# A change to a kernel

A Trainium2 kernel in raw Bass for eight cores. Each change is traced through the code before it is run; then its result is given, and at the end why.

## The inputs

From the reference program:

~~~python
kernel_name = 'mk_vit_tower_postln_d1_tok_img768_r4_0d0924'
~~~

The reference program's inputs, by name, type and shape, before any split over the cores:

~~~text
x: float32 [64, 3, 96, 96]
L0_tok_w: float32 [192, 3, 16, 16]
L0_tok_b: float32 [192]
L0_attn_ln_w: float32 [192]
L0_attn_ln_b: float32 [192]
L0_attn_mf_in_w: float32 [768, 192]
L0_attn_mf_conv_w: float32 [384, 4]
L0_attn_mf_conv_b: float32 [384]
L0_attn_mf_xproj_w: float32 [44, 384]
L0_attn_mf_dt_w: float32 [384, 12]
L0_attn_mf_dt_b: float32 [384]
L0_attn_mf_A_log: float32 [384, 16]
L0_attn_mf_D: float32 [384]
L0_attn_mf_out_w: float32 [192, 384]
L0_attn_mb_in_w: float32 [768, 192]
L0_attn_mb_conv_w: float32 [384, 4]
L0_attn_mb_conv_b: float32 [384]
L0_attn_mb_xproj_w: float32 [44, 384]
L0_attn_mb_dt_w: float32 [384, 12]
L0_attn_mb_dt_b: float32 [384]
L0_attn_mb_A_log: float32 [384, 16]
L0_attn_mb_D: float32 [384]
L0_attn_mb_out_w: float32 [192, 384]
L0_attn_proj_w: float32 [192, 384]
L0_attn_proj_b: float32 [192]
L0_ffn_phi: float32 [192, 64, 1]
L0_ffn_scale: float32 [1]
L0_ffn_w1: float32 [64, 192, 768]
L0_ffn_b1: float32 [64, 768]
L0_ffn_w2: float32 [64, 768, 192]
L0_ffn_b2: float32 [64, 192]
~~~

## The kernel

This version passes the check below. Parts that the changes do not touch are left out, as marked.

~~~python
import concourse.bass as bass
from concourse import mybir
from contextlib import ExitStack
F32, BF16 = mybir.dt.float32, mybir.dt.bfloat16
ALU = mybir.AluOpType
ACT = mybir.ActivationFunctionType
AX = mybir.AxisListType
CORES = 8
ALL_IMAGES, COLORS, SIDE, PATCH = 64, 3, 96, 16
GRID = SIDE // PATCH
M = GRID * GRID
IMAGES = ALL_IMAGES // CORES
T = IMAGES * M
PIXELS = COLORS * PATCH * PATCH
KC = PIXELS // 128
PIECE_TOKENS = (T, 252, 504, 504, 504, 252)
PIECES, PIECE = len(PIECE_TOKENS), max(PIECE_TOKENS)
PIECE_AT = [KC * sum(PIECE_TOKENS[:p]) for p in range(PIECES + 1)]
assert PIECE_AT[-1] == CORES * KC * T
REST_RING = 3
HALVES = 2
D = 192
DH = D // 2
DI = 2 * D
CH = DI // 128
W = CH * T
HALF = W // 2
C_ROWS, DECAYS, FLOWS = 3, 3, 4
NS, DR = 16, 12
BC = 2 * NS
SPLIT = 3 * BC
XD = SPLIT + DR
BLK = 2 * M
NBLK = T // BLK
EXPERTS, HID = 64, 768
HC = HID // 128
PAIRS = EXPERTS // 2
FOURS = EXPERTS // 4
W1_COLS = 3 * HID
W2_COLS = 2 * HC * D
PAIR_COLS = W1_COLS + W2_COLS
# ... lines 42 to 49 stand in the diff
BANK = 512
PACK128 = {"conv_w": 2 * CH * 4, "conv_b": 2 * CH, "dt_b": 2 * CH, "d_skip": 2 * CH, "a_log": 2 * CH * NS}
PACK96 = {"in_wT": 4 * 2 * DI, "phi": 2 * EXPERTS, "ln_w": 2, "ln_b": 2}
PACKOUT = {"out_w": 4 * DI, "proj_wT": 4 * D}
class Tally:
    def __init__(self, sem):
        self.sem, self.n = sem, 0
    def add(self, instruction):
        instruction.then_inc(self.sem, 1)
        self.n += 1
        return self.n
    def settle(self, engine, instruction):
        engine.wait_ge(self.sem, self.add(instruction))
def allocate(nc, stack, buffers, shapes, dtype=F32):
    for name, shape in shapes.items():
        buffers[name] = stack.enter_context(nc.sbuf_tensor(name, shape, dtype))[:]
def semaphores(nc, stack, names):
    return [stack.enter_context(nc.semaphore(name)) for name in names.split()]
def bank(mem, k, cols=BANK, rows=128, off=0):
    return mem.psum[0:rows, k * BANK + off:k * BANK + off + cols]
def two_banks(mem, k, cols, rows=128):
    return mem.psum[0:rows, k * BANK:(k + 2) * BANK].rearrange("p (a t) -> p a t", a=2)[:, :, 0:cols]
def parts(packed, layout):
    out, at = {}, 0
    for name, cols in layout.items():
# ... lines 75 to 77 left out
def row_stats(nc, mem, ve, rows_of, made=None, first=1):
# ... lines 79 to 81 left out
        last = nc.vector.bn_stats(mem.stats[:, i, :], rows_of(i))
    return last
def layernorm_scale(nc, mem, ve, chain, var_ready):
    for i in range(NBLK):
        last = nc.vector.bn_aggr(mem.moments[:, i, :], mem.stats[:, i, :])
    chain.settle(ve, last)
    nc.vector.tensor_scalar(mem.rstd, mem.moments[:, :, 1], 1e-5, None, ALU.add).then_inc(var_ready, 1)
def normalise(nc, mem, ve, chain, rows_in, rows_out, std_ready, count, normed):
    ve.wait_ge(std_ready, count)
    chain.settle(ve, nc.vector.reciprocal(mem.rstd, mem.rstd))
    for i in range(NBLK):
        step = nc.vector.tensor_scalar(rows_out(i), rows_in(i), mem.moments[:, i, 0:1], mem.rstd[:, i:i + 1],
                                       ALU.subtract, ALU.mult)
        if i % 2 == 1:
            step.then_inc(normed, 1)
def upper_halves(tile):
    return tile.bitcast(BF16).rearrange("p (n h) -> p n h", h=2)[:, :, 1]
def hold_clock(nc, mem, k, count):
    for _ in range(count):
        nc.tensor.transpose(bank(mem, k, 128), mem.ident, mem.ident)
def load_w1(engine, mem, w, pair, loaded):
    slot = pair % W1_SLOTS
    engine.dma_start(mem.w1_slots[slot], w["experts"][pair][:, 0:W1_COLS]).then_inc(loaded.w1[slot], 16)
# ... lines 105 to 110 stand in the diff
def patch_stage(nc, mem, w, loaded):
    with ExitStack() as stack:
        (w_loaded, row_loaded, ident_steps, prep, turned_w, kept_w, ws_made, ws_kept, rest_made, low_made, acc_made, sized, reduced, own_used, chain_sem, spread, top, quantised, var_ready, std_ready, normed, cols_made,
         cols_kept, mixed, mix_kept, squared, phi_sums, phi_root, a_exp) = semaphores(
            nc, stack, " ".join("p_" + x for x in (
# ... lines 116 to 118 left out
        x_loaded = semaphores(nc, stack, " ".join(f"p_x_loaded{p}" for p in range(PIECES)))
        tok_loaded = semaphores(nc, stack, "p_tok_loaded0 p_tok_loaded1")
# ... lines 121 to 127 left out
        def chunk_cols(p, half=None):
            step = KC // HALVES
            return slice(0, KC * tokens(p)) if half is None else slice(half * step * tokens(p), (half + 1) * step * tokens(p))
        def high(p, half=None):
            return upper_halves(mem.x[p][:, chunk_cols(p, half)])
        def rest(p, half=None):
            return mem.x_rest[p % REST_RING][:, chunk_cols(p, half)]
        def middle(p, half=None):
            return upper_halves(rest(p, half))
        def low(p, half=None):
# ... lines 138 to 140 left out
        def features(p):
            at = 2 + 2 * ((p - 1) % 3)
# ... lines 143 to 146 left out
        with nc.Block() as block:
            @block.sync
            def _(sp):
# ... lines 150 to 154 left out
                for p in range(1, PIECES):
                    cols = slice(PIECE_AT[p] - PIECE_AT[1], PIECE_AT[p + 1] - PIECE_AT[1])
# ... lines 157 to 160 left out
            def _(pool):
                step = Tally(ident_steps)
# ... lines 163 to 175 left out
            def _(act):
# ... lines 177 to 188 left out
                for p in range(1, PIECES):
# ... lines 190 to 192 left out
                    for k, (of, to) in enumerate(zip(features(p), sizes(p))):
                        step = nc.scalar.activation(to, of, ACT.Abs, bias=mem.tok_ab[:, k:k + 1], scale=mem.wq_scale[:, k:k + 1])
# ... lines 195 to 211 left out
            def _(ve):
                chain = Tally(chain_sem)
                def split(p):
                    ve.wait_ge(x_loaded[p], 16)
                    if p >= REST_RING:
                        ve.wait_ge(acc_made, p - REST_RING + 1)
                    for half in range(HALVES):
                        raw = mem.x[p][:, chunk_cols(p, half)]
                        nc.vector.tensor_tensor(rest(p, half), raw, high(p, half), ALU.subtract).then_inc(rest_made, 1)
                    for half in range(HALVES):
                        ve.wait_ge(rest_made, HALVES * p + half + 1)
                        nc.vector.tensor_tensor(low(p, half), rest(p, half), middle(p, half), ALU.subtract).then_inc(low_made, 1)
                def own_features():
                    ve.wait_ge(acc_made, 1)
                    ve.wait_ge(ws_kept, 1)
                    for k in range(2):
                        at = chain.add(nc.vector.tensor_tensor(mem.h[:, 2 * k:2 * k + 2, :], token_rows(k),
# ... lines 229 to 239 left out
                for half in range(2):
                    raw, peak, scale, inverse = mem.tok_raw[:, half], *(x[:, half:half + 1] for x in (mem.wq_max, mem.wq_scale, mem.wq_inv))
# ... lines 242 to 279 left out
            def _(pe):
# ... lines 281 to 305 left out
                def own_tokens(x, kind):
                    for kc in range(KC):
                        for i in range(NBLK):
                            last = nc.tensor.matmul(token_rows(i // 2)[:, i % 2], x[:, kc, i * BLK:(i + 1) * BLK], mem.tok_wT[:, kc, :],
                                                    start=kind == 0 and kc == 0 and i % 2 == 0, stop=kind == 2 and kc == KC - 1,
                                                    skip_group_check=True)
# ... lines 312 to 361 left out
Y_BANK, B_BANK, C_BANK, IN_BANK = (0, 6), 2, 3, 4
# ... lines 363 to 372 left out
def mixer_stage(nc, mem, w, loaded):
    with ExitStack() as stack:
# ... lines 375 to 390 left out
        def chunk(tile, c):
            return tile[:, c * T:(c + 1) * T]
# ... lines 393 to 406 left out
        def half(tile, a):
            return tile[:, a * HALF:(a + 1) * HALF]
# ... lines 409 to 419 left out
        with nc.Block() as block:
            @block.sync
            def _(sp):
                for pair in range(EARLY):
                    load_pair(sp, mem, w, pair, loaded)
                load_w1(sp, mem, w, SLOTS, loaded)
                sp.wait_ge(lazy_made, len(LAZY))
                for pair in range(EARLY, EARLY + MIDDLE):
# ... lines 428 to 433 stand in the diff
                    if kind in "uz":
                        col = (c + (CH if kind == "z" else 0)) * 128
                        for part in range(2):
                            at = (2 * d + part) * 2 * DI + col
                            last = nc.tensor.matmul(out, mem.in_wT[:, at:at + 128], mem.hT[:, part, :], start=part == 0, stop=part == 1)
                    elif kind == "xd":
                        pe.wait_ge(silu_done, (d + 1) * CH)
                        for k in range(CH):
                            at = (d * CH + k) * XD
# ... lines 443 to 457 left out
                def spread_b(u):
                    d, n = divmod(u, NS)
                    pe.wait_ge(split_ready, d + 1)
                    if u >= 1:
                        pe.wait_ge(in_made, u)
# ... lines 463 to 481 left out
                def add_y(u):
                    d, n = divmod(u, NS)
                    pe.wait_ge(z_made, u + 1)
                    for a in range(2):
                        last = nc.tensor.matmul(bank(mem, Y_BANK[d] + a, HALF), mem.ident, half(flow(u), a), start=n == 0, stop=n == NS - 1,
                                                skip_group_check=True)
                        if n == NS - 1:
                            last.then_inc(y_whole, 1)
                    if n < NS - 1:
                        last.then_inc(y_added, 1)
                def add_chunk(u):
# ... lines 493 to 495 left out
                    else:
                        pe.wait_ge(gated, 2 + c)
                    for k in range(CH):
# ... lines 499 to 503 left out
                        for a in range(2):
                            low, high = max(c * T, a * HALF), min((c + 1) * T, (a + 1) * HALF)
                            if low < high:
                                at = k * T - c * T
                                last = nc.tensor.matmul(bank(mem, Y_BANK[1] + a, high - low, 128, low - a * HALF), mem.ident,
                                                        flow(u)[:, at + low:at + high], start=False, stop=c == a + 1 and k == CH - 1, skip_group_check=True)
# ... lines 510 to 516 stand in the diff
                def out_product(d, c, i):
                    pe.wait_ge(gated, 3 + c if d == 1 else 1 if c == 0 else 2)
                    step = nc.tensor.matmul(out_psum(i), mem.gated[d][:, c * T + i * BLK:c * T + (i + 1) * BLK],
                                            mem.mix_wT[:, d, c, :], start=False,
                                            stop=d == 1 and c == CH - 1, skip_group_check=True)
# ... lines 522 to 568 left out
                for c in range(1, CH):
                    for i in range(NBLK):
                        step = out_product(1, c, i)
# ... lines 572 to 574 left out
            def _(act):
                def start_conv(d, c):
                    act.wait_ge(made, job("u", d, c) + 1)
                    nc.scalar.activation(chunk(mem.u[d], c), bank(mem, job_bank("u", d, c), T), ACT.Identity,
                                         bias=mem.conv_b[:, d * CH + c:d * CH + c + 1],
                                         scale=mem.conv_w[:, (d * CH + c) * 4 + 3:(d * CH + c) * 4 + 4]).then_inc(conv_started, 1)
                def silu_channel(d, c):
                    act.wait_ge(conv_done, d * CH + c + 1)
                    nc.scalar.activation(chunk(mem.u[d], c), chunk(mem.u[d], c), ACT.Silu).then_inc(silu_done, 1)
                def silu_gate(d, c):
                    if (d, c) == (0, 0):
                        act.wait_ge(made, job("z", 0, 0) + 1)
                        nc.scalar.activation(chunk(mem.gate[0], 0), bank(mem, job_bank("z", 0, 0), T), ACT.Silu).then_inc(act_freed, 1)
                    else:
                        act.wait_ge(lazy_made, lazy("z", d, c) + 1)
                        nc.scalar.activation(chunk(mem.gate[d], c), lazy_bank("z", d, c), ACT.Silu).then_inc(lazy_freed, 1)
                def keep_z(c):
                    act.wait_ge(lazy_made, lazy("z", 1, c) + 1)
                    act.wait_ge(less_error, 1)
                    nc.scalar.activation(chunk(mem.gate[1], c), lazy_bank("z", 1, c), ACT.Copy).then_inc(lazy_freed, 1)
                def silu_kept():
                    act.wait_ge(lazy_freed, len(LAZY))
                    nc.scalar.activation(mem.gate[1], mem.gate[1], ACT.Silu).then_inc(gate1_ready, 1)
                def keep_xd(d):
# ... lines 599 to 602 left out
                        act.wait_ge(lazy_made, lazy("xd", 1, 0) + 1)
                        xd_psum = lazy_bank("xd", 1, 0)[0:XD]
                    nc.scalar.activation(mem.xd[d][SPLIT:XD], xd_psum[SPLIT:XD], ACT.Copy).then_inc(xd_kept, 1)
                    nc.scalar.activation(mem.split[d], xd_psum[0:SPLIT], ACT.Copy).then_inc(high_kept, 1)
                    if d == 1:
# ... lines 608 to 614 stand in the diff
                    nc.scalar.activation(chunk(t_exp[0], c), bank(mem, job_bank("dt", 0, c), T), ACT.Abs,
                                         bias=mem.dt_b[:, c:c + 1]).then_inc(act_freed, 1)
                def size_and_rest(c):
                    act.wait_ge(lazy_made, lazy("dt", 1, c) + 1)
                    dt_psum, bias = lazy_bank("dt", 1, c), mem.dt_b[:, CH + c:CH + c + 1]
                    nc.scalar.activation(chunk(t_exp[1], c), dt_psum, ACT.Abs, bias=bias).then_inc(sized, 1)
                    nc.scalar.activation(chunk(mem.dt[1], c), dt_psum, ACT.Relu, bias=bias).then_inc(lazy_freed, 1)
                def exp_sizes(d):
# ... lines 623 to 626 left out
                    nc.scalar.activation(t_exp[d], t_exp[d], ACT.Exp, scale=-1.0).then_inc(exp_done, 1)
# ... lines 628 to 633 left out
                def decay(u):
# ... lines 635 to 641 left out
                    for k in range(CH):
                        c, state = (k, n) if u < WHOLE_UNITS else (u - WHOLE_UNITS, WHOLE_UNITS - NS + k)
                        at = (d * CH + c) * NS + state
# ... lines 645 to 771 left out
            def _(ve):
                chain, tap = Tally(ve_chain), Tally(tap_chain)
                def taps(d):
                    tap_at = [0] * CH
                    for c, k in ((0, 1), (0, 2), (1, 1), (0, 3), (1, 2), (2, 1), (1, 3), (2, 2), (2, 3)):
# ... lines 777 to 782 left out
                        at = (d * CH + c) * 4 + 3 - k
                        step = nc.vector.scalar_tensor_tensor(tile[:, :, now], raw[:, :, then], mem.conv_w[:, at:at + 1],
# ... lines 785 to 791 left out
                def split_rest():
                    ve.wait_ge(high_kept, 1)
                    nc.vector.tensor_tensor(mem.xd[0][0:SPLIT], bank(mem, job_bank("xd", 0, 0), T, SPLIT), mem.split[0],
                                            ALU.subtract).then_inc(ve_freed, 1)
                def rest_of_size(c):
                    ve.wait_ge(act_freed, freed(job("dt", 0, c), "a"))
                    nc.vector.tensor_scalar(chunk(mem.dt[0], c), bank(mem, job_bank("dt", 0, c), T), mem.dt_b[:, c:c + 1], 0.0,
                                            ALU.add, ALU.max).then_inc(ve_freed, 1)
                def steps():
                    ve.wait_ge(exp_done, 1)
                    nc.vector.tensor_scalar(t_one[0], t_exp[0], 1.0, None, ALU.add).then_inc(one_made, 1)
# ... lines 803 to 807 left out
                    nc.vector.tensor_tensor(mem.dt[0], mem.dt[0], t_log[0], ALU.add).then_inc(dt0_ready, 1)
                    ve.wait_ge(split_ready, 1)
                    ve.wait_ge(dt0_ready, 1)
                    nc.vector.tensor_tensor(mem.dtu[0], mem.dt[0], mem.u[0], ALU.mult).then_inc(dtu0_ready, 1)
                def state_in(u):
# ... lines 813 to 817 left out
                    ve.wait_ge(b_made, min(u, WHOLE_UNITS) + 1)
                    if u < WHOLE_UNITS:
                        source, row = chunks(mem.dtu[d]), bank(mem, B_BANK, T).unsqueeze(1).broadcast_to([128, CH, T])
                    else:
                        source, row = chunk(mem.dtu[1], u - WHOLE_UNITS).unsqueeze(1).broadcast_to([128, CH, T]), chunks(last_rows())
                    nc.vector.tensor_tensor(chunks(in_psum()), source, row, ALU.mult).then_inc(in_made, 1)
                def scan(u):
                    ve.wait_ge(in_made, u + 1)
                    ve.wait_ge(decayed, u + 1)
                    if u >= FLOWS:
                        d, n = divmod(flow_before(u), NS)
                        if n == NS - 1:
                            ve.wait_ge(y_whole, 2)
                        else:
                            ve.wait_ge(y_added, flow_before(u) + 1 - d)
                    order = slice(None, None, 1) if u < NS else slice(W - 1, None, -1)
                    tile = flow(u)
                    nc.vector.tensor_tensor_scan(tile[:, order], mem.decay[u % DECAYS][:, order], in_psum()[:, order], 0.0,
                                                 ALU.mult, ALU.add).then_inc(scanned, 1)
                def gate(a):
                    ve.wait_ge(y_whole, a + 1)
                    ve.wait_ge(lazy_freed, lazy("z", 0, CH - 1) + 1)
                    nc.vector.tensor_tensor(half(mem.gated[0], a), bank(mem, Y_BANK[0] + a, HALF), half(mem.gate[0], a), ALU.mult).then_inc(gated, 1)
                def gate_chunk(c):
                    ve.wait_ge(y_whole, 2 + c + 1)
                    ve.wait_ge(gate1_ready, 1)
                    if c == 1:
                        tail = HALF - T
                        y = mem.psum[:, Y_BANK[1] * BANK + T:Y_BANK[1] * BANK + T + 2 * (BANK - T)].rearrange("p (a t) -> p a t", a=2)[:, :, 0:tail]
                        gate, out = (chunk(x[1], c).rearrange("p (a t) -> p a t", a=2) for x in (mem.gate, mem.gated))
                    else:
                        y = bank(mem, Y_BANK[1] + c // 2, T, 128, 0 if c == 0 else 2 * T - HALF)
                        gate, out = chunk(mem.gate[1], c), chunk(mem.gated[1], c)
                    nc.vector.tensor_tensor(out, y, gate, ALU.mult).then_inc(gated, 1)
# ... lines 852 to 867 left out
                for k in range(1, CH):
                    tile = chunk(flow(UNITS - 1), k)
                    nc.vector.tensor_tensor(tile, tile, chunk(mem.last_c, k), ALU.mult).then_inc(last_z_made, 1)
# ... lines 871 to 875 left out
C_TURNED_BANK = 7
def lay_wide(nc, mem, pairs):
    wide = bank(mem, 2, NBLK * 2 * EXPERTS).rearrange("p (a e i n) -> p e n a i", a=NBLK, e=2, i=2)
    for e in range(2):
        last = nc.vector.tensor_copy(mem.xs[:, pairs, 2 * e, e * IMAGES:(e + 1) * IMAGES].rearrange("p n (a i) -> p n a i", i=2), wide[:, e, pairs])
    return last
def lay_narrow(nc, mem, pairs):
    narrow = bank(mem, 3, NBLK * EXPERTS).rearrange("p (a i n) -> p n a i", a=NBLK, i=2)
    for e in range(2):
        half = slice(e * 64, (e + 1) * 64)
# ... lines 886 to 912 stand in the diff
                step.settle(pool, nc.gpsimd.memset(mem.mask[:, 0:1], 0.0))
                step.settle(pool, nc.gpsimd.memset(mem.mask[0:M, 0:1], 1.0))
                step.settle(pool, nc.gpsimd.tensor_scalar(mem.mask[:, 1:2], mem.mask[:, 0:1], -1.0, 1.0, ALU.mult, ALU.add))
                step.settle(pool, nc.gpsimd.memset(mem.owner4, 0.0))
# ... lines 917 to 922 left out
            def _(ve):
                chain = Tally(chain_sem)
                layernorm_scale(nc, mem, ve, chain, var_ready)
                ve.wait_ge(std_ready, 1)
                chain.settle(ve, nc.vector.scalar_tensor_tensor(mem.norm, mem.rstd, 1e-12, mem.norm, ALU.mult, ALU.max))
                chain.settle(ve, nc.vector.reciprocal(mem.norm, mem.norm))
                for i in range(NBLK):
                    nc.vector.tensor_scalar(mem.xn[:, i, :], sums(mem, i), mem.moments[:, i, 0:1], mem.norm[:, i:i + 1],
                                            ALU.subtract, ALU.mult).then_inc(xn_ready, 1)
# ... lines 932 to 935 left out
                last.then_inc(normed, 1)
                lT = lT_psum.rearrange("p (b t) -> p b t", t=M)
                eT = mem.eT.rearrange("p (b t) -> p b t", t=M)
                over_tokens = mem.tok_stat.unsqueeze(2).broadcast_to([EXPERTS, IMAGES, M])
                over_slots = mem.slot_stat.unsqueeze(2).broadcast_to([BLK, NBLK, EXPERTS])
                ve.wait_ge(l_made, 1)
# ... lines 942 to 964 stand in the diff
                nc.scalar.activation(mem.norm, mem.moments[:, :, 1], ACT.Sqrt, scale=float(D))
                nc.scalar.activation(mem.rstd, mem.rstd, ACT.Sqrt).then_inc(std_ready, 1)
                for half in range(2):
                    act.wait_ge(xn_turned, half + 1)
# ... lines 969 to 979 stand in the diff
                for half in range(2):
                    for i in range(NBLK):
                        pe.wait_ge(xn_ready, i + 1)
                        last = nc.tensor.transpose(turn_psum[half][:, i * BLK:(i + 1) * BLK], mem.xn[:, i, half * DH:(half + 1) * DH],
# ... lines 984 to 994 left out
                last.then_inc(lc_made, 1)
                pe.wait_ge(normed, 1)
                for i in range(NBLK):
                    nc.tensor.matmul(sums(mem, i), mem.ident[0:BLK, 0:BLK], mem.h2[:, i, :], start=i % 2 == 0, stop=False, skip_group_check=True)
# ... lines 999 to 1009 stand in the diff
                        last = nc.tensor.matmul(bank(mem, 3, EXPERTS, 128, i * EXPERTS)[e * 64:(e + 1) * 64], mem.xn[:, i, 128:D],
                                                both[:, e * EXPERTS:(e + 1) * EXPERTS], start=True, stop=True)
# ... lines 1012 to 1034 stand in the diff
                    load_w2(sp, mem, w, pair, loaded)
                    if pair + ahead < PAIRS:
                        first_weights(pair + ahead)
                sp.wait_ge(down_made, (PAIRS - 1 - SLOTS) // 2 + 1)
                cut = 2 * (HC - LAST_CHUNKS) * D
                for cols, arrived in ((slice(0, cut), loaded.w2), (slice(cut, W2_COLS), loaded.rest)):
                    for pair in (PAIRS - 2, PAIRS - 1):
                        sp.dma_start(mem.w2_slots[pair % SLOTS][:, cols], w["experts"][pair][:, W1_COLS:][:, cols]).then_inc(arrived[pair % SLOTS], 16)
                sp.wait_ge(normed, 2)
                sp.dma_start(out[0:2].rearrange("a p m -> p a m"), mem.h2[:, 0:2, :]).then_inc(sent, 16)
                sp.wait_ge(sent, 32)
            @block.tensor
# ... lines 1047 to 1071 stand in the diff
                        pick = mem.ident[0:EXPERTS, 4 * g + e:4 * g + e + 1].broadcast_to([EXPERTS, 32])
                        last = nc.tensor.matmul(bank(mem, SHARE_BANK, T)[32 * e:32 * (e + 1)], pick, mem.cT, start=True, stop=True)
                    last.then_inc(share_made, 1)
                def turn(g):
                    pe.wait_ge(copied, g + 1)
                    if g >= 1:
                        pe.wait_ge(biased, 4 * g)
# ... lines 1079 to 1088 stand in the diff
                        down_chunks(g, range(HC)).then_inc(down_made, 1)
                    else:
                        down_chunks(g, range(HC - LAST_CHUNKS))
                def down_rest():
                    g = FOURS - 1
                    for pair in (2 * g, 2 * g + 1):
                        pe.wait_ge(loaded.rest[pair % SLOTS], 16)
                    down_chunks(g, range(HC - LAST_CHUNKS, HC)).then_inc(down_made, 1)
                def down_chunks(g, chunks):
                    for c in chunks:
                        for e in range(4):
                            at = (2 * c + e % 2) * D
# ... lines 1101 to 1103 left out
                def join(g):
                    pe.wait_ge(ys_kept, g + 1)
                    pe.wait_ge(share_kept, g + 1)
                    for i in range(NBLK):
                        last = nc.tensor.matmul(sums(mem, i), mem.share[:, i * BLK:(i + 1) * BLK], mem.ys, start=False,
                                                stop=g == FOURS - 1, skip_group_check=True)
                        if i % 2 == 1:
                            last.then_inc(summed, 1)
                def bias():
# ... lines 1113 to 1119 stand in the diff
                    if g == 1:
                        bias()
                    if g >= 1:
                        down(g - 1)
                        join(g - 1)
# ... lines 1125 to 1142 left out
            def _(act):
                def gelu(g):
                    act.wait_ge(biased, 4 * g + 4)
                    if g >= 1:
                        act.wait_ge(down_made, g)
                    nc.scalar.activation(mem.hidden, mem.biased, ACT.Gelu).then_inc(hidden_ready, 1)
                def keep_ys(g):
                    act.wait_ge(down_made, g + 1)
# ... lines 1151 to 1158 stand in the diff
                    if g + 1 < FOURS:
                        gelu(g + 1)
                act.wait_ge(var_ready, 1)
                nc.scalar.activation(mem.rstd, mem.rstd, ACT.Sqrt).then_inc(std_ready, 1)
                act.wait_ge(shift_ready, 1)
                for i in range(2, NBLK):
                    nc.scalar.activation(mem.h2[:, i, :], sums(mem, i), ACT.Identity, bias=mem.norm[:, i:i + 1],
                                         scale=mem.rstd[:, i:i + 1]).then_inc(last_normed, 1)
                act.wait_ge(last_normed, NBLK - 2)
                nc.scalar.dma_start(out[2:NBLK].rearrange("a p m -> p a m"), mem.h2[:, 2:NBLK, :]).then_inc(sent, 16)
            @block.vector
# ... lines 1170 to 1176 stand in the diff
                def add_bias(g):
                    ve.wait_ge(turned, g + 1)
                    if g >= 1:
                        ve.wait_ge(hidden_ready, g)
                    for hh in range(2):
                        for a in range(2):
# ... lines 1183 to 1185 left out
                            nc.vector.tensor_tensor(dst.rearrange("p t (e b) -> p t e b", e=2), src.rearrange("p t (e b) -> p t e b", e=2),
                                                    b1.unsqueeze(3).broadcast_to([128, 3, 2, IMAGES]), ALU.add).then_inc(biased, 1)
                def keep_share(g):
                    ve.wait_ge(share_made, g + 1)
                    if g >= 1:
# ... lines 1191 to 1197 stand in the diff
                    add_bias(g)
                    if g == FOURS - 2:
                        copy_up(FOURS - 1)
                    keep_share(g)
                chain.settle(ve, row_stats(nc, mem, ve, lambda i: sums(mem, i), summed, 2 * FOURS - 1))
                layernorm_scale(nc, mem, ve, chain, var_ready)
                ve.wait_ge(std_ready, 1)
                chain.settle(ve, nc.vector.reciprocal(mem.rstd, mem.rstd))
                nc.vector.scalar_tensor_tensor(mem.norm, mem.moments[:, :, 0], -1.0, mem.rstd, ALU.mult, ALU.mult).then_inc(shift_ready, 1)
                for i in range(2):
                    nc.vector.tensor_scalar(mem.h2[:, i, :], sums(mem, i), mem.moments[:, i, 0:1], mem.rstd[:, i:i + 1],
                                            ALU.subtract, ALU.mult).then_inc(normed, 1)
def build(nc, w, out):
    buffers = {}
    with ExitStack() as stack:
        buffers["psum"] = stack.enter_context(nc.psum_tensor("psum", [128, 8 * BANK], F32))[:]
# ... lines 1214 to 1226 left out
        slots = [early[:, s * PAIR_COLS:(s + 1) * PAIR_COLS] for s in range(EARLY)]
        with ExitStack() as prelude:
            allocate(nc, prelude, buffers, {"pack96": [DH, sum(PACK96.values())], "dt_wT": [XD, 2 * DI], "hT": [DH, 2, T]})
            buffers |= parts(buffers["pack96"], PACK96)
# ... lines 1231 to 1238 stand in the diff
        buffers |= parts(buffers["pack128"], PACK128)
        buffers["xproj_wT"] = buffers["dtu1"][:, 0:2 * CH * XD]
        with ExitStack() as before:
            allocate(nc, before, buffers, {
                "tok_raw": [128, 2, PIXELS], "packout": [DH, sum(PACKOUT.values())], "ones": [128, 128], "tok_ab": [128, 2],
                "wq_max": [128, 2], "wq_scale": [128, 2], "wq_inv": [128, 2], "f_max": [128, 2, PIECES - 1], "f_size0": [128, 3 * PIECE // 2],
                "f_size1": [128, 3 * PIECE // 2], "one_max": [128, 1], "own_peak": [BLK, 1], "top_max": [1, 1], "q_scale": [BLK, 1], "q_inv": [BLK, 1],
                "ws_row": [BLK, D], "b_row": [BLK, D], "h": [BLK, NBLK, D], "hn": [BLK, NBLK, D], "proj_bias": [BLK, D],
                "phi_sq": [DH, 2 * EXPERTS], "phi_n2": [DH, EXPERTS], "phi_scale": [DH, 1]})
# ... lines 1248 to 1261 stand in the diff
        last = slots[SLOTS - 1][:, W1_COLS:]
        cut = NBLK * D
        buffers["xn"] = last[0:BLK, 0:cut].rearrange("p (i d) -> p i d", i=NBLK)
        buffers["xnT"] = last[0:DH, cut:cut + 2 * T].rearrange("p (h t) -> p h t", h=2)
# ... lines 1266 to 1277 left out
        at = 0
        for name, cols in (("up_out", HID // 2), ("biased", HC * 32), ("hidden", HC * 32)):
            buffers[name] = buffers["rows"][:, at:at + cols]
            at += cols
        assert at <= NBLK * D
        mem = type("Memory", (), buffers)
        loaded = type("Loaded", (), {part: semaphores(nc, stack, " ".join(f"loaded_{part}_{s}" for s in range(W1_SLOTS)))
# ... lines 1285 to 1292 stand in the diff
    from concourse.bass_utils import run_bass_kernel_spmd as run
    a = {name.removeprefix("L0_"): np.asarray(value) for name, value in inputs.items()}
    ways = ("attn_mf_", "attn_mb_")
    def by_rows(v, p):
        return v.reshape(-1, p, v.shape[-1]).transpose(1, 0, 2).reshape(p, -1)
    def both(name, p, turn=False):
# ... lines 1299 to 1306 left out
        assert [pieces[n].shape[1] for n in layout] == list(layout.values())
# ... lines 1308 to 1319 left out
    w1 = a["ffn_w1"].reshape(PAIRS, 2, D, HID)
    w1 = np.stack([w1[:, 0, 0:128], w1[:, :, 128:].reshape(PAIRS, 128, HID), w1[:, 1, 0:128]], axis=2).reshape(PAIRS, 128, W1_COLS)
    w2 = a["ffn_w2"].reshape(PAIRS, 2, HC, 128, D).transpose(0, 3, 2, 1, 4).reshape(PAIRS, 128, 2 * HC * D)
# ... lines 1323 to 1340 left out
~~~

## The check

Each version is built for the chip and then run in the instruction-level simulator with its race detector on. The run must end, and the outputs must be finite and agree with the reference within bounds. A version can fail by a data race, a semaphore race, a deadlock, NaN or inf, wrong values, a read of memory that it has not written, or a refusal by the build. The simulator fills memory that was never written with NaN and refuses most reads of bytes that still belong to an earlier tile. The race detector takes semaphore waits and drains, with what follows from them, as order. Queue order serves between TensorE's matmuls and transposes, except in the row-tile case below; on another engine it does not order a compute instruction's write after an earlier compute instruction's read, whatever the distance. It also counts as data races, when nothing orders them, two engines on one PSUM bank and 32-partition quadrant, reads included; two matmuls from different row tiles of one tiling mode into one bank and quadrant; and two Pool instructions in which different Q7 cores both read or both write the same 16 partitions, the cores being counted from each operand's start partition. A wait on an engine's compute instruction covers its earlier compute instructions. Most reads of SBUF or PSUM bytes last written under another tensor's name are refused, padding included.

## Change 1, to the kernel above

~~~diff
--- before.py
+++ after.py
@@ -42,8 +42,10 @@
 EARLY, MIDDLE, LATE = 7, 1, 3
 SLOTS = EARLY + MIDDLE + LATE
 W1_SLOTS = SLOTS + 1
+FIRST_PART = W2_COLS // 2
 HOLD_FIRST, HOLD_SECOND, HOLD_LAST = {4: 20, 3: 20}, {4: 20, 3: 20}, (20, 6, 4)
 LAST_CHUNKS = 2
+HOLD_LAID = 3
 X_COLS = CORES * KC * T
 QMAX = 127.0
 ROUND = 12582912.0
@@ -105,6 +107,9 @@
 def load_w2(engine, mem, w, pair, loaded):
     slot = pair % SLOTS
     engine.dma_start(mem.w2_slots[slot], w["experts"][pair][:, W1_COLS:]).then_inc(loaded.w2[slot], 16)
+def load_w2_part(engine, mem, w, pair, cols, loaded):
+    slot = pair % SLOTS
+    engine.dma_start(mem.w2_slots[slot][:, cols], w["experts"][pair][:, W1_COLS:][:, cols]).then_inc(loaded.w2[slot], 16)
 def load_pair(engine, mem, w, pair, loaded):
     load_w1(engine, mem, w, pair, loaded)
     load_w2(engine, mem, w, pair, loaded)
@@ -428,6 +433,8 @@
                     load_pair(sp, mem, w, pair, loaded)
                 sp.wait_ge(gated, 2)
                 load_w1(sp, mem, w, EARLY + MIDDLE, loaded)
+                sp.wait_ge(y_added, NS + 6)
+                load_w2_part(sp, mem, w, EARLY + MIDDLE, slice(0, FIRST_PART), loaded)
             @block.tensor
             def _(pe):
                 def product(out, kind, d, c):
@@ -510,7 +517,7 @@
                     last.then_inc(y_whole, 1)
                 def add_skip(d, a):
                     pe.wait_ge(skip_ready, d * CH + CH - 1 + a)
-                    nc.tensor.matmul(bank(mem, Y_BANK[d] + a, HALF), mem.ident, half(mem.gated[d], a), start=False, stop=False, skip_group_check=True)
+                    nc.tensor.matmul(bank(mem, Y_BANK[d] + a, HALF), mem.ident, half(mem.u[d], a), start=False, stop=False, skip_group_check=True)
                 def residual(i):
                     pe.wait_ge(gated, 1)
                     nc.tensor.matmul(out_psum(i), mem.ident[0:BLK, 0:BLK], mem.h2[:, i, :], start=i % 2 == 0, stop=False, skip_group_check=True)
@@ -608,7 +615,7 @@
                         nc.scalar.activation(mem.xd[1][0:SPLIT], xd_psum[0:SPLIT], ACT.Copy).then_inc(lazy_freed, 1)
                 def skip(d, c):
                     act.wait_ge((dtu0_ready, dtu1_ready)[d], 1)
-                    nc.scalar.activation(chunk(mem.gated[d], c), chunk(mem.u[d], c), ACT.Copy,
+                    nc.scalar.activation(chunk(mem.u[d], c), chunk(mem.u[d], c), ACT.Copy,
                                          scale=mem.d_skip[:, d * CH + c:d * CH + c + 1]).then_inc(skip_ready, 1)
                 def size(c):
                     act.wait_ge(made, job("dt", 0, c) + 1)
@@ -886,27 +893,45 @@
         last = nc.scalar.activation(mem.xs[half, pairs, 1, e * IMAGES:(e + 1) * IMAGES].rearrange("p n (a i) -> p n a i", i=2),
                                     narrow[half, pairs], ACT.Copy)
     return last
-def route_stage(nc, mem, w, loaded):
+UP_BANK = 6
+def up_products(nc, mem, pe, g, loaded, begun):
+    for pair in (2 * g, 2 * g + 1):
+        pe.wait_ge(loaded.w1[pair % W1_SLOTS], 16 * (pair // W1_SLOTS + 1))
+    for a in range(2):
+        pair = 2 * g + a
+        for k in range(3):
+            for hh in range(2):
+                row = 32 * (2 * a + hh)
+                at = k * HID + hh * HID // 2
+                last = nc.tensor.matmul(bank(mem, UP_BANK + g % 2, HID // 2)[row:row + 2 * IMAGES], mem.xs[:, pair, k, :],
+                                        mem.w1_slots[pair % W1_SLOTS][:, at:at + HID // 2], start=k == 0, stop=k == 2)
+        last.then_inc(begun.up_made, 1)
+def freed_first_weights(nc, mem, sp, w, pair, loaded, begun):
+    sp.wait_ge(begun.up_made, pair - W1_SLOTS + 1)
+    load_w1(sp, mem, w, pair, loaded)
+def route_stage(nc, mem, w, loaded, begun):
     with ExitStack() as stack:
         (chain_sem, var_ready, std_ready, normed, xn_ready, xn_turned, xn_kept, l_made, lc_made,
-         tok_shift, tok_exp, slot_shift, slot_exp, d_ready, d_turned, d_masked, mask_made, c_ready, xs_made) = semaphores(
+         tok_shift, tok_exp, slot_shift, slot_exp, d_ready, d_turned, d_masked, late_masked, mask_made, c_ready, c_turned, xs_made) = semaphores(
             nc, stack, " ".join("r_" + x for x in (
                 "chain var std normed xn_ready xn_turned xn_kept l_made lc_made tok_shift tok_exp slot_shift "
-                "slot_exp d_ready d_turned d_masked mask_made c_ready xs_made").split()))
+                "slot_exp d_ready d_turned d_masked late_masked mask_made c_ready c_turned xs_made").split()))
         turn_psum = [bank(mem, 2 + half, T, DH) for half in range(2)]
         lT_psum = bank(mem, 4, T, EXPERTS)
         lc_psum = bank(mem, 5, NBLK * EXPERTS, BLK).rearrange("p (a n) -> p a n", a=NBLK)
-        d_psum = bank(mem, 6, NBLK * EXPERTS, BLK).rearrange("p (a n) -> p a n", a=NBLK)
+        d_psum = [bank(mem, k, 2 * EXPERTS, BLK) for k in (6, 4)]
+        d_split = [x.rearrange("p (a n e) -> p a e n", a=2, e=2) for x in d_psum]
         c_psum = bank(mem, C_TURNED_BANK, T, EXPERTS)
         with nc.Block() as block:
             @block.sync
             def _(sp):
-                load_w2(sp, mem, w, EARLY + MIDDLE, loaded)
+                load_w2_part(sp, mem, w, EARLY + MIDDLE, slice(FIRST_PART, W2_COLS), loaded)
                 for pair in range(EARLY + MIDDLE + 1, SLOTS - 1):
                     load_pair(sp, mem, w, pair, loaded)
                 load_w1(sp, mem, w, SLOTS - 1, loaded)
                 sp.wait_ge(xs_made, 1)
                 load_w2(sp, mem, w, SLOTS - 1, loaded)
+                freed_first_weights(nc, mem, sp, w, W1_SLOTS, loaded, begun)
             @block.gpsimd
             def _(pool):
                 step = Tally(mask_made)
@@ -942,23 +967,25 @@
                 chain.settle(ve, nc.vector.tensor_reduce(mem.tok_stat, lT, AX.X, ALU.max))
                 nc.vector.tensor_tensor(eT, lT, over_tokens, ALU.subtract).then_inc(tok_shift, 1)
                 ve.wait_ge(lc_made, 1)
-                chain.settle(ve, nc.vector.tensor_reduce(mem.slot_stat, lc_psum, AX.X, ALU.max))
-                nc.vector.tensor_tensor(lc_psum, lc_psum, over_slots, ALU.subtract).then_inc(slot_shift, 1)
+                peaks = chain.add(nc.vector.tensor_reduce(mem.slot_stat, lc_psum, AX.X, ALU.max))
                 ve.wait_ge(tok_exp, 1)
                 chain.settle(ve, nc.vector.tensor_reduce(mem.tok_stat, eT, AX.X, ALU.add))
                 chain.settle(ve, nc.vector.reciprocal(mem.tok_stat, mem.tok_stat))
                 nc.vector.tensor_tensor(eT, eT, over_tokens, ALU.mult).then_inc(d_ready, 1)
+                ve.wait_ge(chain.sem, peaks)
+                nc.vector.tensor_tensor(lc_psum, lc_psum, over_slots, ALU.subtract).then_inc(slot_shift, 1)
+                ve.wait_ge(d_turned, 1)
+                ve.wait_ge(mask_made, 8)
+                for i in range(2):
+                    step = nc.vector.tensor_scalar(mem.d_pair[:, 0:2, :, i, :], d_split[0], mem.mask[:, i:i + 1], None, ALU.mult)
+                step.then_inc(d_masked, 1)
                 ve.wait_ge(slot_exp, 1)
                 chain.settle(ve, nc.vector.tensor_reduce(mem.slot_stat, lc_psum, AX.X, ALU.add))
                 chain.settle(ve, nc.vector.reciprocal(mem.slot_stat, mem.slot_stat))
-                ve.wait_ge(d_turned, 1)
-                ve.wait_ge(mask_made, 8)
-                for i in range(2):
-                    nc.vector.tensor_scalar(mem.d_pair[:, :, :, i, :], d_psum.rearrange("p a (n e) -> p a e n", e=2), mem.mask[:, i:i + 1],
-                                            None, ALU.mult).then_inc(d_masked, 1)
                 nc.vector.tensor_tensor(mem.c_soft, lc_psum, over_slots, ALU.mult).then_inc(c_ready, 1)
                 ve.wait_ge(xs_made, 1)
-                lay_wide(nc, mem, slice(0, 2))
+                lay_wide(nc, mem, slice(0, 2)).then_inc(begun.wide_laid, 1)
+                lay_wide(nc, mem, slice(2, PAIRS)).then_inc(begun.wide_laid, 1)
             @block.scalar
             def _(act):
                 act.wait_ge(var_ready, 1)
@@ -969,11 +996,20 @@
                     nc.scalar.activation(mem.xnT[:, half, :], turn_psum[half], ACT.Copy).then_inc(xn_kept, 1)
                 act.wait_ge(tok_shift, 1)
                 nc.scalar.activation(mem.eT, mem.eT, ACT.Exp).then_inc(tok_exp, 1)
+                act.wait_ge(d_turned, 1)
+                act.wait_ge(mask_made, 8)
+                for i in range(2):
+                    step = nc.scalar.activation(mem.d_pair[:, 2:4, :, i, :], d_split[1], ACT.Copy, scale=mem.mask[:, i:i + 1])
+                step.then_inc(late_masked, 1)
                 act.wait_ge(slot_shift, 1)
                 nc.scalar.activation(lc_psum, lc_psum, ACT.Exp).then_inc(slot_exp, 1)
                 act.wait_ge(xs_made, 1)
                 act.wait_ge(mask_made, 8)
-                lay_narrow(nc, mem, slice(0, 2))
+                lay_narrow(nc, mem, slice(0, 2)).then_inc(begun.narrow_laid, 1)
+                lay_narrow(nc, mem, slice(2, PAIRS)).then_inc(begun.narrow_laid, 1)
+                act.wait_ge(c_turned, 1)
+                nc.scalar.activation(mem.cT, c_psum, ACT.Copy).then_inc(begun.c_kept, 1)
+                act.preload_act_table(ACT.Gelu)
             @block.tensor
             def _(pe):
                 hold_clock(nc, mem, 3, 24)
@@ -999,11 +1035,12 @@
                 hold_clock(nc, mem, 3, 6)
                 pe.wait_ge(d_ready, 1)
                 for i in range(NBLK):
-                    last = nc.tensor.transpose(d_psum[:, i], mem.eT[:, i * BLK:(i + 1) * BLK], mem.ident[0:EXPERTS, 0:EXPERTS])
+                    last = nc.tensor.transpose(d_psum[i // 2][:, i % 2 * EXPERTS:(i % 2 + 1) * EXPERTS], mem.eT[:, i * BLK:(i + 1) * BLK], mem.ident[0:EXPERTS, 0:EXPERTS])
                 last.then_inc(d_turned, 1)
                 hold_clock(nc, mem, 3, 5)
-                pe.wait_ge(d_masked, 2)
                 for i in range(NBLK):
+                    if i % 2 == 0:
+                        pe.wait_ge((d_masked, late_masked)[i // 2], 1)
                     both = mem.d_pair[:, i].rearrange("p e i n -> p (e i n)")
                     nc.tensor.matmul(bank(mem, 2, 2 * EXPERTS, 128, i * 2 * EXPERTS), mem.xn[:, i, 0:128], both, start=True, stop=True)
                     for e in range(2):
@@ -1012,23 +1049,27 @@
                 last.then_inc(xs_made, 1)
                 pe.wait_ge(c_ready, 1)
                 for i in range(NBLK):
-                    nc.tensor.transpose(c_psum[:, i * BLK:(i + 1) * BLK], mem.c_soft[:, i, :], mem.ident[0:BLK, 0:BLK])
-UP_BANK, TURN_BANK, DOWN_BANK, SHARE_BANK = 6, 4, 5, 2
-def expert_stage(nc, mem, w, out, loaded):
+                    last = nc.tensor.transpose(c_psum[:, i * BLK:(i + 1) * BLK], mem.c_soft[:, i, :], mem.ident[0:BLK, 0:BLK])
+                last.then_inc(c_turned, 1)
+                hold_clock(nc, mem, 4, HOLD_LAID)
+                pe.wait_ge(begun.wide_laid, 1)
+                pe.wait_ge(begun.narrow_laid, 1)
+                up_products(nc, mem, pe, 0, loaded, begun)
+TURN_BANK, DOWN_BANK, SHARE_BANK = 4, 5, 2
+def expert_stage(nc, mem, w, out, loaded, begun):
     with ExitStack() as stack:
-        (up_made, copied, turned, biased, hidden_ready, down_made, ys_kept, share_made, share_kept, summed, chain_sem,
-         var_ready, std_ready, shift_ready, normed, last_normed, sent, wide_laid, narrow_laid, c_kept) = semaphores(
+        (copied, turned, biased, hidden_ready, down_made, ys_kept, share_made, share_kept, summed, chain_sem,
+         var_ready, std_ready, shift_ready, normed, last_normed, sent) = semaphores(
             nc, stack, " ".join("e_" + x for x in (
-                "up_made copied turned biased hidden down_made ys_kept share_made share_kept summed chain var std shift normed last_normed sent wide_laid narrow_laid c_kept").split()))
+                "copied turned biased hidden down_made ys_kept share_made share_kept summed chain var std shift normed last_normed sent").split()))
         HALF_HID = HID // 2
         with nc.Block() as block:
             @block.sync
             def _(sp):
                 def first_weights(pair):
-                    sp.wait_ge(up_made, pair - W1_SLOTS + 1)
-                    load_w1(sp, mem, w, pair, loaded)
+                    freed_first_weights(nc, mem, sp, w, pair, loaded, begun)
                 ahead = W1_SLOTS - SLOTS + 4
-                for pair in range(W1_SLOTS, SLOTS + ahead):
+                for pair in range(W1_SLOTS + 1, SLOTS + ahead):
                     first_weights(pair)
                 for pair in range(SLOTS, PAIRS - 2):
                     sp.wait_ge(down_made, (pair - SLOTS) // 2 + 1)
@@ -1047,25 +1088,15 @@
             def _(pe):
                 def up(g):
                     if g == 1:
-                        pe.wait_ge(wide_laid, 1)
-                        pe.wait_ge(narrow_laid, 1)
-                    for pair in (2 * g, 2 * g + 1):
-                        pe.wait_ge(loaded.w1[pair % W1_SLOTS], 16 * (pair // W1_SLOTS + 1))
+                        pe.wait_ge(begun.wide_laid, 2)
+                        pe.wait_ge(begun.narrow_laid, 2)
                     if g >= 2:
                         pe.wait_ge(copied, g - 1)
-                    for a in range(2):
-                        pair = 2 * g + a
-                        for k in range(3):
-                            for hh in range(2):
-                                row = 32 * (2 * a + hh)
-                                at = k * HID + hh * HALF_HID
-                                last = nc.tensor.matmul(bank(mem, UP_BANK + g % 2, HALF_HID)[row:row + 2 * IMAGES], mem.xs[:, pair, k, :],
-                                                        mem.w1_slots[pair % W1_SLOTS][:, at:at + HALF_HID], start=k == 0, stop=k == 2)
-                        last.then_inc(up_made, 1)
+                    up_products(nc, mem, pe, g, loaded, begun)
                 def share(g):
                     if g == 0:
-                        pe.wait_ge(c_kept, 1)
-                        pe.wait_ge(wide_laid, 1)
+                        pe.wait_ge(begun.c_kept, 1)
+                        pe.wait_ge(begun.wide_laid, 2)
                     else:
                         pe.wait_ge(share_kept, g)
                     for e in range(4):
@@ -1079,10 +1110,12 @@
                     for t in range(3):
                         last = nc.tensor.transpose(bank(mem, TURN_BANK, 128, 128, t * 128), mem.up_out[:, t * 128:(t + 1) * 128], mem.ident)
                     last.then_inc(turned, 1)
+                def w2_loads(pair):
+                    return pair // SLOTS + (2 if pair % SLOTS == EARLY + MIDDLE else 1)
                 def down(g):
                     pe.wait_ge(hidden_ready, g + 1)
                     for pair in (2 * g, 2 * g + 1):
-                        pe.wait_ge(loaded.w2[pair % SLOTS], 16 * (pair // SLOTS + 1))
+                        pe.wait_ge(loaded.w2[pair % SLOTS], 16 * w2_loads(pair))
                     if g >= 1:
                         pe.wait_ge(ys_kept, g)
                     if g < FOURS - 1:
@@ -1113,7 +1146,8 @@
                     for i in range(NBLK):
                         nc.tensor.matmul(sums(mem, i), mem.cT[:, i * BLK:(i + 1) * BLK], mem.b2, start=False, stop=False, skip_group_check=True)
                 for g in range(FOURS - 2):
-                    up(g)
+                    if g >= 1:
+                        up(g)
                     share(g)
                     turn(g)
                     hold_clock(nc, mem, 3, HOLD_FIRST.get(FOURS - g, 0))
@@ -1151,8 +1185,6 @@
                     if g >= 1:
                         act.wait_ge(summed, 2 * g)
                     nc.scalar.activation(mem.ys, bank(mem, DOWN_BANK, D), ACT.Copy).then_inc(ys_kept, 1)
-                lay_narrow(nc, mem, slice(2, PAIRS)).then_inc(narrow_laid, 1)
-                nc.scalar.activation(mem.cT, bank(mem, C_TURNED_BANK, T, EXPERTS), ACT.Copy).then_inc(c_kept, 1)
                 gelu(0)
                 for g in range(FOURS):
                     keep_ys(g)
@@ -1170,7 +1202,7 @@
             def _(ve):
                 chain = Tally(chain_sem)
                 def copy_up(g):
-                    ve.wait_ge(up_made, 2 * (g + 1))
+                    ve.wait_ge(begun.up_made, 2 * (g + 1))
                     if g >= 1:
                         ve.wait_ge(turned, g)
                     nc.vector.tensor_copy(mem.up_out, bank(mem, UP_BANK + g % 2, HALF_HID)).then_inc(copied, 1)
@@ -1191,7 +1223,6 @@
                         ve.wait_ge(summed, 2 * g)
                     nc.vector.tensor_tensor(mem.share.rearrange("p (b t) -> p b t", t=M), bank(mem, SHARE_BANK, T).rearrange("p (b t) -> p b t", t=M),
                                             mem.owner.unsqueeze(2).broadcast_to([128, IMAGES, M]), ALU.mult).then_inc(share_kept, 1)
-                lay_wide(nc, mem, slice(2, PAIRS)).then_inc(wide_laid, 1)
                 for g in range(FOURS):
                     if g < FOURS - 1:
                         copy_up(g)
@@ -1231,8 +1262,8 @@
         allocate(nc, stack, buffers, {"middle_slot": [128, MIDDLE * PAIR_COLS], "w1_slot": [128, W1_COLS]})
         slots += [buffers["middle_slot"]]
         mixer = stack.enter_context(ExitStack())
-        allocate(nc, mixer, buffers, {"dt0": [128, W], "dtu0": [128, W], "gate0": [128, W]})
-        assert 3 * W >= W1_COLS
+        allocate(nc, mixer, buffers, {"dt0": [128, W], "dtu0": [128, W], "u0": [128, W], "u1": [128, W]})
+        assert 3 * W >= W1_COLS and 4 * W >= W1_COLS + FIRST_PART
         allocate(nc, mixer, buffers, {
             "pack128": [128, sum(PACK128.values())], "a_neg": [128, 2 * CH * NS], "mix_wT": [128, 2, CH, D], "dtu1": [128, W]})
         allocate(nc, mixer, buffers, {"pick": [SPLIT, BC]}, BF16)
@@ -1248,14 +1279,14 @@
             allocate(nc, before, buffers, {"tok_wT": [128, KC, D]}, BF16)
             buffers |= parts(buffers["packout"], PACKOUT)
         with ExitStack() as during:
-            names = ("u0", "u1", "decay0", "decay1", "flow0", "flow1", "flow2", "flow3", "dt1", "gate1", "decay2")
+            names = ("gate0", "decay0", "decay1", "flow0", "flow1", "flow2", "flow3", "dt1", "gate1", "decay2")
             allocate(nc, during, buffers, {**{x: [128, W] for x in names}, **{f"c_row{i}": [128, T] for i in range(C_ROWS)}, "xd1": [XD, T]})
             buffers["xd"] = [buffers["dtu0"][0:XD, 0:T], buffers["xd1"]]
             allocate(nc, during, buffers, {"split0": [SPLIT, T], "split1": [SPLIT, T]}, BF16)
         for x, n in (("u", 2), ("decay", DECAYS), ("flow", FLOWS), ("dt", 2), ("dtu", 2), ("gate", 2), ("f_size", 2), ("c_row", C_ROWS), ("split", 2)):
             buffers[x] = [buffers[f"{x}{i}"] for i in range(n)]
         buffers["last_c"] = buffers["flow3"]
-        buffers["gated"] = buffers["u"]
+        buffers["gated"] = buffers["gate"]
         mixer.close()
         late = stack.enter_context(nc.sbuf_tensor("late_slots", [128, LATE * PAIR_COLS], F32))[:]
         slots += [late[:, s * PAIR_COLS:(s + 1) * PAIR_COLS] for s in range(LATE)]
@@ -1285,8 +1316,10 @@
                                      for part in ("w1", "w2", "rest")})
         patch_stage(nc, mem, w, loaded)
         mixer_stage(nc, mem, w, loaded)
-        route_stage(nc, mem, w, loaded)
-        expert_stage(nc, mem, w, out, loaded)
+        names = ("wide_laid", "narrow_laid", "c_kept", "up_made")
+        begun = type("Begun", (), dict(zip(names, semaphores(nc, stack, " ".join(names)))))
+        route_stage(nc, mem, w, loaded, begun)
+        expert_stage(nc, mem, w, out, loaded, begun)
 def kernel(**inputs):
     import numpy as np
     import concourse.bacc as bacc
~~~

### Trace

1. Hunks in order.
   - Constants FIRST_PART = 1152 and HOLD_LAID = 3.
   - `load_w2_part` added.
   - Mixer SP: half of pair 8's w2 is loaded after `y_added` reaches NS+6.
   - `add_skip` and `skip` use `mem.u[d]` by name.
   - `up_products` and `freed_first_weights` are factored out.
   - Route: `d_psum` is split over banks 6 and 4, ACT masks bank 4, and slot softmax work is reordered. All laying, the cT copy, a Gelu table preload and up(0) move in. `begun` holds four shared semaphores.
   - Expert: matching removals, plus `w2_loads`.
   - Allocation: u0 and u1 join the mixer base, gate0 moves to `during`, and `gated` = `gate`.

2. Sizes. T = 288 and W = 864. W1_COLS = 2304, W2_COLS = 2304, PAIR_COLS = 4608. The new base is dt0 0..864, dtu0 864..1728, u0 1728..2592, u1 2592..3456. Slot 8 is `late[0:4608]`: its w1 covers 0..2304 and the first w2 part 2304..3456. 4W = 3456 meets the assert exactly, and 3456 bytes per tile needs no padding to a 32-byte multiple. pack128 starts at 3456, untouched.

3. Does the larger base overflow? `during` goes from 10944 to 10080 words while the base gains 864, so that peak is unchanged. `before` sums to 8384 words (7808 plus 576 for the bf16 tok_wT), below 10080. The mixer total of 15802 exceeds the late slots' 13824. No growth.

4. Does w1 of pair 8 overwrite a live u0? It goes out after `sp.wait_ge(gated, 2)`. `gate(a)` waits `y_whole` a+1, set by the last PE matmul of each Y bank. `add_skip(0, a)` has stop=False and belongs to that sum, so it is an earlier PE instruction. `skip(0,c)` feeds it through skip_ready. The xd product read u0 before dt0 and dtu0 could exist. gated[0] is no longer in u0 but in gate0, inside slot 9, which is first loaded in the route stage.

5. Does the part load overwrite a live u1? `sp.wait_ge(y_added, NS + 6)` is 22. Direction 0 gives 15 increments (n = 0..14), so 22 is add_y of direction 1, n = 6. The readers of u1 after `silu_channel` are the xd product, dtu1, `skip(1,c)` and `add_skip(1,a)`. The place of add_skip(1,a) in the PE loop is left out. If it stands before that add_y, the wait covers every reader. The printed lines neither show nor refute this. The final chunks write gate1, no longer u1.

6. Are `gate` and `gate_chunk` safe in place? Each reads and writes the same elements with the same view. gate0 waits lazy_freed, gate1 waits gate1_ready. Before the change, skip already wrote u in place through the alias, so the skip name change alters no bytes. out_product waits on gated.

7. Counts on loaded.w2[8]. Pair 8 gives 32, pair 19 gives 48, pair 30 (30 % 11 = 8) gives 64 from its cut load. `w2_loads` gives 0+2, 1+2, 2+2, that is 32, 48, 64. Pair 31, slot 9: 2+1, 48. Two DMAs share the semaphore, but the first wait asks for both in full, and pair 19 is issued only after down_made. These close exactly.

8. w1 ring. Route loads pair 12 into slot 0 after up_made ≥ 1, the last matmul of pair 0. Expert continues with range(13, 16) and then pair + 5. Nothing is loaded twice or skipped.

9. Bank 4 as d_psum[1]. lT_psum was read by the VE max and subtract, both before d_ready on VE. PE transposes wait d_ready. For i = 0..3 they land in bank 6 cols 0 and 64, then bank 4 cols 0 and 64. `d_split` has shape [72,2,2,32], matching `d_pair[:, 0:2, :, i, :]`. VE reads bank 6 and ACT reads bank 4, so there is no collision. The ACT scale is a per-partition operand, legal there.

10. Slot softmax. The max into slot_stat has number `peaks`; later settles on the same semaphore already passed it, so the subtract sees slot_stat and its write follows the max's read. ACT then exponentiates bank 5 after slot_shift. The later reduce overwrites slot_stat, read by the subtract: slot_exp follows slot_shift, closing that write after read.

11. Is there a waiting cycle? VE: d_ready, slot_shift, wait d_turned, d_masked, wait slot_exp. ACT: tok_exp, wait d_turned, late_masked, wait slot_shift, slot_exp. PE: d_ready, d_turned, then waits d_masked at i=0 and late_masked at i=2. VE sets slot_shift before it needs ACT again. No cycle.

12. Slot 10's w2 loads after xs_made over xn and xnT. PE's reads of xn finish with xs_made. slot_stat is now also written without order against that load, but the passing code already read it in the c_soft product with no such order, under the same detector, so those bytes cannot lie in that slot. The same holds for c_soft.

13. New route tail. c transposes go to bank 7, then hold_clock writes bank 4: PE has waited late_masked, so ACT's reads are over. up_products writes bank 6 after d_masked. It reads xs pairs 0 and 1 after wide_laid 1 and narrow_laid 1, while pairs 2 and up are written in other columns. VE reads bank 2 and ACT banks 3 and then 7 after c_turned. The placement of cT and the rest of xs is in lines left out; cT is written after the eT, xn and c_soft reads.

14. Expert. up(0) is skipped, copy_up(0) waits begun.up_made 2, g = 1 waits both lays at 2, and share(0) waits c_kept and wide_laid 2. Every increment of a `begun` semaphore comes from one engine in order. The removed lay and cT lines went with their increments, now in route.

15. `act.preload_act_table(ACT.Gelu)` comes after ACT's last Copy in route. The Trainium skill does not say whether the builder offers that call; its argument is the function gelu uses next.

16. Weighing: no printed line yields a fault. The riskiest access is the DMA over u1 during the mixer, held by `sp.wait_ge(y_added, NS + 6)`. It would be a data race only if add_skip(1,a) is issued later than n = 6. The forecast is a pass.

Verdict before the run: it passes the check (chance of passing: 80 in 100).

### Result

The version passed the check. It also gave the right result on a Trainium2 chip.

## Why change 1 passed

A near version failed with a data race:

~~~text
PsumBankConflict: PSUM bank conflict (core 0): DVE READ(psum) and the earlier Activation READ(psum) both use PSUM bank 6, partitions 0-31, and nothing orders them: the earlier instruction is Activation instruction #202 and engine DVE is only synchronized with Activation instructions through #201.
Prior Instruction I-2087 : ACT Activation wait:S[r_mask_made]>=8 out=[dt.float32@rows_set+288:[[768, 72], [64, 8], [1, 32]]] in=[dt.float32@psum_set+3072:[[4096, 72], [64, 4], [1, 2], [2, 32]], 0, dt.float32@mask_set+1:[[2, 72], [1, 1]], 0] func=ActivationFunctionType.Copy  update:S[r_d_masked]++1
[cut]
~~~

From that version to this one (the hunks that bear on the fault; 2 others are left out):

~~~diff
--- before.py
+++ after.py
@@ -913,13 +913,13 @@
     with ExitStack() as stack:
         (chain_sem, var_ready, std_ready, normed, xn_ready, xn_turned, xn_kept, l_made, lc_made,
-         tok_shift, tok_exp, slot_shift, slot_exp, d_ready, d_turned, d_masked, mask_made, c_ready, c_turned, xs_made) = semaphores(
+         tok_shift, tok_exp, slot_shift, slot_exp, d_ready, d_turned, d_masked, late_masked, mask_made, c_ready, c_turned, xs_made) = semaphores(
             nc, stack, " ".join("r_" + x for x in (
                 "chain var std normed xn_ready xn_turned xn_kept l_made lc_made tok_shift tok_exp slot_shift "
-                "slot_exp d_ready d_turned d_masked mask_made c_ready c_turned xs_made").split()))
+                "slot_exp d_ready d_turned d_masked late_masked mask_made c_ready c_turned xs_made").split()))
         turn_psum = [bank(mem, 2 + half, T, DH) for half in range(2)]
         lT_psum = bank(mem, 4, T, EXPERTS)
         lc_psum = bank(mem, 5, NBLK * EXPERTS, BLK).rearrange("p (a n) -> p a n", a=NBLK)
-        d_psum = bank(mem, 6, NBLK * EXPERTS, BLK).rearrange("p (a n) -> p a n", a=NBLK)
-        d_split = d_psum.rearrange("p a (n e) -> p a e n", e=2)
+        d_psum = [bank(mem, k, 2 * EXPERTS, BLK) for k in (6, 4)]
+        d_split = [x.rearrange("p (a n e) -> p a e n", a=2, e=2) for x in d_psum]
         c_psum = bank(mem, C_TURNED_BANK, T, EXPERTS)
         with nc.Block() as block:
@@ -977,5 +977,7 @@
                 ve.wait_ge(d_turned, 1)
                 ve.wait_ge(mask_made, 8)
-                nc.vector.tensor_scalar(mem.d_pair[:, :, :, 0, :], d_split, mem.mask[:, 0:1], None, ALU.mult).then_inc(d_masked, 1)
+                for i in range(2):
+                    step = nc.vector.tensor_scalar(mem.d_pair[:, 0:2, :, i, :], d_split[0], mem.mask[:, i:i + 1], None, ALU.mult)
+                step.then_inc(d_masked, 1)
                 ve.wait_ge(slot_exp, 1)
                 chain.settle(ve, nc.vector.tensor_reduce(mem.slot_stat, lc_psum, AX.X, ALU.add))
@@ -997,5 +999,7 @@
                 act.wait_ge(d_turned, 1)
                 act.wait_ge(mask_made, 8)
-                nc.scalar.activation(mem.d_pair[:, :, :, 1, :], d_split, ACT.Copy, scale=mem.mask[:, 1:2]).then_inc(d_masked, 1)
+                for i in range(2):
+                    step = nc.scalar.activation(mem.d_pair[:, 2:4, :, i, :], d_split[1], ACT.Copy, scale=mem.mask[:, i:i + 1])
+                step.then_inc(late_masked, 1)
                 act.wait_ge(slot_shift, 1)
                 nc.scalar.activation(lc_psum, lc_psum, ACT.Exp).then_inc(slot_exp, 1)
@@ -1032,9 +1036,10 @@
                 pe.wait_ge(d_ready, 1)
                 for i in range(NBLK):
-                    last = nc.tensor.transpose(d_psum[:, i], mem.eT[:, i * BLK:(i + 1) * BLK], mem.ident[0:EXPERTS, 0:EXPERTS])
+                    last = nc.tensor.transpose(d_psum[i // 2][:, i % 2 * EXPERTS:(i % 2 + 1) * EXPERTS], mem.eT[:, i * BLK:(i + 1) * BLK], mem.ident[0:EXPERTS, 0:EXPERTS])
                 last.then_inc(d_turned, 1)
-                hold_clock(nc, mem, 3, 4)
-                pe.wait_ge(d_masked, 2)
+                hold_clock(nc, mem, 3, 5)
                 for i in range(NBLK):
+                    if i % 2 == 0:
+                        pe.wait_ge((d_masked, late_masked)[i // 2], 1)
                     both = mem.d_pair[:, i].rearrange("p e i n -> p (e i n)")
                     nc.tensor.matmul(bank(mem, 2, 2 * EXPERTS, 128, i * 2 * EXPERTS), mem.xn[:, i, 0:128], both, start=True, stop=True)
~~~

Both engines start masking on the same event: VectorE and ScalarE each wait `d_turned` ≥ 1 and `mask_made` ≥ 8, and neither waits for the other. The place most likely to break is therefore the PSUM bank that each one reads.

The line that keeps it right is `d_psum = [bank(mem, k, 2 * EXPERTS, BLK) for k in (6, 4)]`. VectorE reads only `d_split[0]` (bank 6) and ScalarE only `d_split[1]` (bank 4). Blocks 0 and 1 go to bank 6, and blocks 2 and 3 to bank 4.

In the near version one `d_psum` lay in bank 6, and both engines read all four blocks. The message names the ScalarE Copy I-2087, which updates `r_d_masked`, against a DVE read of bank 6, partitions 0-31. The DVE instruction is not named; it is likely the `tensor_scalar` with `mem.mask[:, 0:1]`.

The deciding rule is in the message and the PSUM page: two engines may not use one bank and quadrant unordered, reads included.

Bank 4 is free by then. The reads of `lT_psum` precede `d_ready`, on which the transposes wait. PE's later writes to bank 4 follow `late_masked`, and `up_products` writes bank 6 after `d_masked`. The change touches these lines.

The trace in hindsight. The forecast was right. Step 9 decided it: "VE reads bank 6 and ACT reads bank 4", with step 13 closing the reuse of both banks. Recounted: 15 + 7 = 22 for `y_added`; waits of 32, 48 and 64 for pairs 8, 19 and 30; 2304 + 1152 = 3456 = 4W; 5722 + 10080 = 15802 words.

Step 5 rested on left-out lines for where `add_skip(1, a)` is issued, and steps 12 and 13 on left-out placements of `slot_stat`, `c_soft`, `cT` and `xs`. The pass settles these for the simulator, and the build settles the `preload_act_table` doubt of step 15. Step 16 ranked the load over `u1` as riskiest, while the near version's failure lay in the masking that step 9 checked.

To carry over. When a change shares the evacuation of a PSUM tile between VectorE and ScalarE behind one common wait, check that each engine reads its own bank, since unordered reads of one bank and quadrant conflict. Check also that the bank taken over has had its last reader ordered before the new writes.
